# Pacing of the Pool engine's indirect row gathers in the edge and message stage

A Trainium2 kernel in raw Bass, reviewed for correctness before it was run.

## The reference

~~~python
import numpy as np
import jax
import jax.numpy as jnp
def _softmax(x, axis=-1):
    return jax.nn.softmax(x, axis=axis)
def _gelu(x):
    return jax.nn.gelu(x, approximate=True)
def _silu(x):
    return jax.nn.silu(x)
def _sigmoid(x):
    return jax.nn.sigmoid(x)
def _layernorm(x, axis=-1, eps=1e-05):
    m = jnp.mean(x, axis=axis, keepdims=True)
    v = jnp.var(x, axis=axis, keepdims=True)
    return (x - m) / jnp.sqrt(v + eps)
def _scatter_add(tgt, idx, src, axis=0):
    return tgt.at[idx].add(src)
def _segment_sum(src, seg, n):
    return jax.ops.segment_sum(src, seg, n)
kernel_name = 'mk_gnn_resnorm_d2_gnn_r8_ce1a88'
def setup_inputs(seed: int=0):
    np.random.seed(seed)
    _w = jnp.asarray
    def _rec_inputs():
        import jax
        import jax.numpy as jnp
        _gk = jax.random.key(seed)
        x = -0.0003713 + 1 * jax.random.normal(jax.random.fold_in(_gk, 1), (6250, 256), jnp.float32)
        _s = jax.random.randint(jax.random.fold_in(_gk, 2), (100000,), 0, 6250, jnp.int32)
        _d = jax.random.randint(jax.random.fold_in(_gk, 3), (100000,), 0, 6250, jnp.int32)
        _loop = jnp.arange(6250, dtype=jnp.int32)
        src = jnp.concatenate([_s, _d, _loop])
        dst = jnp.concatenate([_d, _s, _loop])
        _o = jnp.argsort(dst, stable=True)
        src = src[_o]
        dst = dst[_o]
        edge_attr_128 = -0.000128692 + 0.999872 * jax.random.normal(jax.random.fold_in(_gk, 12), (206250, 128), jnp.float32)
        edge_attr_64 = -5.3897e-05 + 0.999841 * jax.random.normal(jax.random.fold_in(_gk, 13), (206250, 64), jnp.float32)
        return (x, src, dst, edge_attr_128, edge_attr_64)
    x, src, dst, edge_attr_128, edge_attr_64 = _rec_inputs()
    def _L0_gnn_setup():
        import jax, jax.numpy as jnp
        import numpy as np
        N_NODES = 6250
        N_EDGES = 50000
        D_NODE = 256
        D_EDGE = 64
        LN_EPS = 1e-06
        def _layer_norm(x, scale, bias):
            mu = jnp.mean(x, axis=-1, keepdims=True)
            var = jnp.mean(jnp.square(x - mu), axis=-1, keepdims=True)
            return (x - mu) * jax.lax.rsqrt(var + LN_EPS) * scale + bias
        def _glorot(key, shape):
            fan_in, fan_out = shape
            std = jnp.sqrt(2.0 / (fan_in + fan_out))
            return std * jax.random.normal(key, shape, dtype=jnp.float32)
        def _relu_mlp_skip(x, Ws, bs):
            n = len(Ws)
            for i, (W, b) in enumerate(zip(Ws, bs)):
                y = x @ W + b
                if i < n - 1:
                    y = jax.nn.relu(y)
                x = x + y if y.shape[-1] == x.shape[-1] else y
            return x
        key = jax.random.key(seed)
        ks = jax.random.split(key, 10)
        inp = {'nodes': jax.random.normal(ks[0], (N_NODES, D_NODE), dtype=jnp.float32), 'edges': jax.random.normal(ks[1], (N_EDGES, D_EDGE), dtype=jnp.float32), 'senders': jax.random.randint(ks[2], (N_EDGES,), 0, N_NODES, dtype=jnp.int32), 'receivers': jax.random.randint(ks[3], (N_EDGES,), 0, N_NODES, dtype=jnp.int32), 'W_message': _glorot(ks[4], (D_NODE + D_EDGE, D_NODE)), 'mlp_W0': _glorot(ks[5], (D_NODE, D_NODE)), 'mlp_b0': jnp.zeros((D_NODE,), jnp.float32), 'mlp_W1': _glorot(ks[6], (D_NODE, D_NODE)), 'mlp_b1': jnp.zeros((D_NODE,), jnp.float32), 'mlp_W2': _glorot(ks[7], (D_NODE, D_NODE)), 'mlp_b2': jnp.zeros((D_NODE,), jnp.float32), 'ln_aggr_scale': jnp.ones((D_NODE,), jnp.float32), 'ln_aggr_bias': jnp.zeros((D_NODE,), jnp.float32), 'ln_out_scale': jnp.ones((D_NODE,), jnp.float32), 'ln_out_bias': jnp.zeros((D_NODE,), jnp.float32)}
        return inp
    _L0_gnn_all = _L0_gnn_setup()
    _L0_gnn_in = {k: v for k, v in _L0_gnn_all.items() if k in ('W_message', 'mlp_W0', 'mlp_b0', 'mlp_W1', 'mlp_b1', 'mlp_W2', 'mlp_b2', 'ln_aggr_scale', 'ln_aggr_bias', 'ln_out_scale', 'ln_out_bias')}
    del _L0_gnn_all
    def _L1_gnn_setup():
        import jax, jax.numpy as jnp
        import numpy as np
        SLOPE = 0.2
        N_NODES = 1250
        N_EDGES = 40000
        D_NODE = 256
        D_EDGE = 128
        D_HID = 256
        key = jax.random.key(seed)
        ks = jax.random.split(key, 10)
        node_features = jax.random.normal(ks[0], (N_NODES, D_NODE), dtype=jnp.float32)
        edge_features = jax.random.normal(ks[1], (N_EDGES, D_EDGE), dtype=jnp.float32)
        edge_index = jax.random.randint(ks[2], (2, N_EDGES), 0, N_NODES, dtype=jnp.int64)
        def lin(k, fan_in, fan_out):
            lim = 1.0 / np.sqrt(fan_in)
            kw, kb = jax.random.split(k)
            W = jax.random.uniform(kw, (fan_in, fan_out), minval=-lim, maxval=lim, dtype=jnp.float32)
            b = jax.random.uniform(kb, (fan_out,), minval=-lim, maxval=lim, dtype=jnp.float32)
            return (W, b)
        w_W, w_b = lin(ks[3], D_NODE, D_HID)
        ew_W, ew_b = lin(ks[4], D_EDGE, D_HID)
        a_W, a_b = lin(ks[5], 3 * D_HID, 1)
        return {'node_features': node_features, 'edge_features': edge_features, 'edge_index': edge_index, 'w_W': w_W, 'w_b': w_b, 'ew_W': ew_W, 'ew_b': ew_b, 'a_W': a_W, 'a_b': a_b}
    _L1_gnn_all = _L1_gnn_setup()
    _L1_gnn_in = {k: v for k, v in _L1_gnn_all.items() if k in ('w_W', 'w_b', 'ew_W', 'ew_b', 'a_W', 'a_b')}
    del _L1_gnn_all
    return {'x': x, 'src': src, 'dst': dst, 'edge_attr_128': edge_attr_128, 'edge_attr_64': edge_attr_64, 'L0_gnn_W_message': _L0_gnn_in['W_message'], 'L0_gnn_mlp_W0': _L0_gnn_in['mlp_W0'], 'L0_gnn_mlp_b0': _L0_gnn_in['mlp_b0'], 'L0_gnn_mlp_W1': _L0_gnn_in['mlp_W1'], 'L0_gnn_mlp_b1': _L0_gnn_in['mlp_b1'], 'L0_gnn_mlp_W2': _L0_gnn_in['mlp_W2'], 'L0_gnn_mlp_b2': _L0_gnn_in['mlp_b2'], 'L0_gnn_ln_aggr_scale': _L0_gnn_in['ln_aggr_scale'], 'L0_gnn_ln_aggr_bias': _L0_gnn_in['ln_aggr_bias'], 'L0_gnn_ln_out_scale': _L0_gnn_in['ln_out_scale'], 'L0_gnn_ln_out_bias': _L0_gnn_in['ln_out_bias'], 'L1_gnn_w_W': _L1_gnn_in['w_W'], 'L1_gnn_w_b': _L1_gnn_in['w_b'], 'L1_gnn_ew_W': _L1_gnn_in['ew_W'], 'L1_gnn_ew_b': _L1_gnn_in['ew_b'], 'L1_gnn_a_W': _L1_gnn_in['a_W'], 'L1_gnn_a_b': _L1_gnn_in['a_b']}
def reference(x, src, dst, edge_attr_128, edge_attr_64, L0_gnn_W_message, L0_gnn_mlp_W0, L0_gnn_mlp_b0, L0_gnn_mlp_W1, L0_gnn_mlp_b1, L0_gnn_mlp_W2, L0_gnn_mlp_b2, L0_gnn_ln_aggr_scale, L0_gnn_ln_aggr_bias, L0_gnn_ln_out_scale, L0_gnn_ln_out_bias, L1_gnn_w_W, L1_gnn_w_b, L1_gnn_ew_W, L1_gnn_ew_b, L1_gnn_a_W, L1_gnn_a_b):
    import jax
    import jax.numpy as jnp
    def _L0_gnn_ref(nodes, edges, senders, receivers, W_message, mlp_W0, mlp_b0, mlp_W1, mlp_b1, mlp_W2, mlp_b2, ln_aggr_scale, ln_aggr_bias, ln_out_scale, ln_out_bias):
        import jax, jax.numpy as jnp
        import numpy as np
        N_NODES = 6250
        N_EDGES = 50000
        D_NODE = 256
        D_EDGE = 64
        LN_EPS = 1e-06
        def _layer_norm(x, scale, bias):
            mu = jnp.mean(x, axis=-1, keepdims=True)
            var = jnp.mean(jnp.square(x - mu), axis=-1, keepdims=True)
            return (x - mu) * jax.lax.rsqrt(var + LN_EPS) * scale + bias
        def _glorot(key, shape):
            fan_in, fan_out = shape
            std = jnp.sqrt(2.0 / (fan_in + fan_out))
            return std * jax.random.normal(key, shape, dtype=jnp.float32)
        def _relu_mlp_skip(x, Ws, bs):
            n = len(Ws)
            for i, (W, b) in enumerate(zip(Ws, bs)):
                y = x @ W + b
                if i < n - 1:
                    y = jax.nn.relu(y)
                x = x + y if y.shape[-1] == x.shape[-1] else y
            return x
        total_nodes = nodes.shape[0]
        sender_features = nodes[senders]
        msg_in = jnp.concatenate([sender_features, edges], axis=-1)
        messages = msg_in @ W_message
        agg = jax.ops.segment_sum(messages, receivers, num_segments=total_nodes)
        h = _layer_norm(jax.nn.relu(agg) + nodes, ln_aggr_scale, ln_aggr_bias)
        nodes_out = _relu_mlp_skip(h, [mlp_W0, mlp_W1, mlp_W2], [mlp_b0, mlp_b1, mlp_b2])
        nodes_new = _layer_norm(nodes + nodes_out, ln_out_scale, ln_out_bias)
        return nodes_new
    def _L1_gnn_ref(node_features, edge_features, edge_index, w_W, w_b, ew_W, ew_b, a_W, a_b):
        import jax, jax.numpy as jnp
        import numpy as np
        SLOPE = 0.2
        N_NODES = 1250
        N_EDGES = 40000
        D_NODE = 256
        D_EDGE = 128
        D_HID = 256
        N = node_features.shape[0]
        lrelu = lambda x: jax.nn.leaky_relu(x, negative_slope=SLOPE)
        h = lrelu(node_features @ w_W + w_b)
        edge_h = lrelu(edge_features @ ew_W + ew_b)
        tgt = edge_index[0]
        nbr = edge_index[1]
        h_i = h[tgt]
        h_j = h[nbr]
        e_ij = jnp.concatenate([h_i, h_j, edge_h], axis=-1) @ a_W + a_b
        seg_max = jax.ops.segment_max(e_ij, tgt, num_segments=N)
        ex = jnp.exp(e_ij - seg_max[tgt])
        seg_sum = jax.ops.segment_sum(ex, tgt, num_segments=N)
        alpha = ex / seg_sum[tgt]
        msg = alpha * h_j
        out = jax.ops.segment_sum(msg, tgt, num_segments=N)
        return lrelu(out)
    edge_index = jnp.stack([src, dst])
    x = _layernorm(x + _L0_gnn_ref(x, edge_attr_64, src, dst, L0_gnn_W_message, L0_gnn_mlp_W0, L0_gnn_mlp_b0, L0_gnn_mlp_W1, L0_gnn_mlp_b1, L0_gnn_mlp_W2, L0_gnn_mlp_b2, L0_gnn_ln_aggr_scale, L0_gnn_ln_aggr_bias, L0_gnn_ln_out_scale, L0_gnn_ln_out_bias), axis=-1)
    x = _layernorm(x + _L1_gnn_ref(x, edge_attr_128, edge_index, L1_gnn_w_W, L1_gnn_w_b, L1_gnn_ew_W, L1_gnn_ew_b, L1_gnn_a_W, L1_gnn_a_b), axis=-1)
    return x
_drawn_inputs = setup_inputs
def setup_inputs(seed=0):
    import zlib
    import numpy as np
    out = dict(_drawn_inputs(seed))
    spreads = {'L0_gnn_mlp_b0': (0.0, 0.276),
     'L0_gnn_mlp_b1': (0.0, 0.342),
     'L0_gnn_mlp_b2': (0.0, 0.336),
     'L0_gnn_ln_aggr_scale': (1.0, 0.2),
     'L0_gnn_ln_aggr_bias': (0.0, 0.1),
     'L0_gnn_ln_out_scale': (1.0, 0.2),
     'L0_gnn_ln_out_bias': (0.0, 0.1)}
    factors = {'edge_attr_128': 6.929, 'L1_gnn_ew_W': 7.481, 'L1_gnn_ew_b': 37.354, 'L1_gnn_a_W': 5.187}
    for name, (base, spread) in spreads.items():
        noise = np.random.default_rng([zlib.crc32(name.encode()), seed]).standard_normal(out[name].shape)
        drawn = base * np.exp(spread * noise) if base else spread * noise
        out[name] = jnp.asarray(drawn.astype(out[name].dtype))
    for name, factor in factors.items():
        out[name] = (out[name] * factor).astype(out[name].dtype)
    return out
~~~

## The kernel before

This version passed the check below.

Parts that the change does not touch are left out, as marked.

~~~python
from contextlib import ExitStack
import concourse.bass as bass
from concourse import mybir
ALU = mybir.AluOpType
ACT = mybir.ActivationFunctionType
F32 = mybir.dt.float32
BF16 = mybir.dt.bfloat16
I32 = mybir.dt.int32
U32 = mybir.dt.uint32
U16 = mybir.dt.uint16
AX = mybir.AxisListType
P = 128
GROUPS = (7, 7, 7, 7, 6)
TURN = len(GROUPS)
CH = sum(GROUPS)
TOFF = tuple(sum(GROUPS[:u]) for u in range(TURN))
L = 16
U = 2
TILES = L * U
EB = 4
SUMS = (5, 5, 5, 4, 4, 4, 4, 4)
HR = 4
SA = sum(SUMS)
NB_SUMS = len(SUMS)
SLOPE = 0.2
LN_EPS = 1e-6
RES_EPS = 1e-5
MASKED = -1e38
WHOLE = 12582912.0
LOWEST = -1e37
# ... lines 31 to 39 left out
def build(nc, a, n_nodes, n_edges):
    z = sizes(n_nodes, n_edges)
    NT, NB, GP, RT, EP, NPM, NCH = (z[n] for n in ("tiles", "blocks", "gp", "rec_tiles", "passes", "most_passes", "chunks"))
    USED, NTA = z["used"], z["sum_tiles"]
    NH = NB + 1
    D = a["x"].shape[1]
    DE0 = a["edge64"].shape[2]
    W0 = D + DE0
    KC = D // P
    HW = D + 2
    NS = NT // L
    NCK = z["block_chunks"]
    LAST_ROWS = n_nodes - (NB - 1) * P
    RC = -(-(RT + P) // P)
    SPAN = RC * P * P
    DUMP = RT * P
    FAR = 4096.0
    DST = 1 << (NB * P - 1).bit_length()
    NBP = NB + NB % 2
# ... lines 59 to 61 left out
    EIGHT = 8
    assert NB < EIGHT * EIGHT and NS <= P
    AT_ONCE = P // (2 * EIGHT)
    PIECE = 512 // (AT_ONCE * EIGHT)
    PIECE_TILES = PIECE * L
    PIECES = [(g, min(PIECE, NS - g)) for g in range(0, NS, PIECE)]
    CELL_BANKS = 7
    nodetab = nc.dram_tensor("nodetab", [NH * P, HW], F32, kind="Internal").ap()
    C = -(-(NPM + 1) // P)
    tab_rows = nc.dram_tensor("tab_rows", [3, C * P], I32, kind="Internal").ap()
    base_rows = nc.dram_tensor("base_rows", [P, C * 2], BF16, kind="Internal").ap()
    x1_rows = nc.dram_tensor("x1_rows", [NH * P, D], F32, kind="Internal").ap()
    recs = nc.dram_tensor("recs", [2 * SPAN, 1], F32, kind="Internal").ap()
    with ExitStack() as top:
        def sb(name, shape, dt=F32, ctx=top):
            return ctx.enter_context(nc.sbuf_tensor(name, shape, dt))
        def sem(name, ctx=top):
            return ctx.enter_context(nc.semaphore(name))
# ... lines 80 to 85 left out
        def stage_sem(name):
            return nc.alloc_semaphore(name=name)
        pairs = [top.enter_context(nc.psum_tensor(f"bank{i}", [P, 1024], F32)) for i in range(4)]
# ... lines 89 to 151 left out
        with ExitStack() as ctx:
# ... lines 153 to 246 left out
            W_LOADS = 1 + 3 + 6 + 1 + KC * 5 + 1 + 3
# ... lines 248 to 285 left out
            @block.gpsimd
            def _(pool):
                nc.gpsimd.iota(iota_i[:], pattern=[[1, P]], base=0, channel_multiplier=0).then_inc(iota_done, 1)
                nc.gpsimd.iota(lane_i[:], pattern=[[1, 1]], base=0, channel_multiplier=1).then_inc(iota_done, 1)
# ... lines 290 to 296 left out
                nc.gpsimd.memset(cells[:], 0.0).then_inc(cleared, 1)
                pool.wait_ge(cand_ready, 1)
                nc.gpsimd.partition_all_reduce(best[:].rearrange("p a b -> p (a b)"), cand[:].rearrange("p a b -> p (a b)"),
                                               P, bass.bass_isa.ReduceOp.max).then_inc(best_ready, 1)
# ... lines 301 to 459 left out
                link(v.tensor_reduce(tile_p[:], jumped[:], AX.X, ALU.add))
                link(v.scalar_tensor_tensor(tile_p[:], pass_n[:], float(SA), tile_p[:], ALU.mult, ALU.add))
                link(v.tensor_scalar(tables_p[:, 1, :], tile_p[:], begin[:, 0:1], float(USED), ALU.add, ALU.min))
                link(v.tensor_copy(tables_p[:, 0, :], block_p[:, 1, :]))
                link(v.memset(block_i[:, 0:1], float(NB)))
                v.tensor_scalar(tables_p[:, 2, :], pass_n[:], float(EP + 1), None, ALU.min).then_inc(tables_ready, 1)
                pieces(7)
                link(v.tensor_scalar(base_p[:, :, 0], block_p[:, 1, :], float(P), None, ALU.mult))
                link(v.tensor_scalar(tile_p[:], pass_n[:], -1.0, None, ALU.add))
                link(v.tensor_tensor(past_p[:], tile_p[:].unsqueeze(2).to_broadcast(wide), ends, ALU.is_ge))
                link(v.tensor_reduce(block_p[:, 0, :], past_p[:], AX.X, ALU.add))
                v.tensor_tensor(base_p[:, :, 1], block_p[:, 1, :], block_p[:, 0, :], ALU.is_equal).then_inc(tables_ready, 1)
                pieces(*range(8, len(PIECES)))
                dve.wait_ge(weights_in, W_LOADS * 16)
                link(v.tensor_scalar(b_low[:], b_mlp[:, 0:2, :], -1.0, None, ALU.mult))
                link(v.tensor_tensor_reduce(junk[:], w_edge[:, 0:D], a_edge[:], 1.0, 0.0, ALU.mult, ALU.add,
                                            w_edge[:, D:D + 1]))
                link(v.tensor_scalar(a_relu[:, 0:D], a_edge[:], 1.0 - SLOPE, None, ALU.mult))
                link(v.memset(a_relu[:, D:D + 1], 1.0))
                link(v.memset(a_relu[:, D + 1:D + 2], -1.0))
                link(v.tensor_copy(b_edge[:, 0:D], ew_b[:]))
                link(v.tensor_tensor_reduce(junk[:], ew_b[:], a_edge[:], 1.0, 0.0, ALU.mult, ALU.add,
                                            b_edge[:, D:D + 1]))
                link(v.tensor_scalar(w_edge[:, D:D + 1], w_edge[:, D:D + 1], SLOPE, None, ALU.mult))
                link(v.tensor_scalar(b_edge[:, D:D + 1], b_edge[:, D:D + 1], SLOPE, None, ALU.mult))
                for t in (w_edge, b_edge):
                    link(v.tensor_scalar(t[:, D + 1:D + 2], t[:, D:D + 1], -1.0, None, ALU.mult))
                dve.wait_ge(placed, 1)
                link(v.tensor_copy(cnt_p[:], banks[7][:, 0:NS]))
                link(v.tensor_reduce(tot_p[:], cnt_p[:], AX.X, ALU.add))
                v.tensor_scalar(diag[:, 0:NB], ident[:, 0:NB], tot_p[:, 0:1], None, ALU.mult).then_inc(tot_ready, 1)
                dve.wait_ge(tot_row, 1)
                link(v.tensor_scalar(cnt[:, 0:NB], banks[0][:, 0:NB], float(P - 1), None, ALU.add))
                dve.wait_ge(cnt_turned, 1)
                link(v.tensor_reduce(most_g[0:NS, :], banks[1][0:NS, 0:NB], AX.X, ALU.max))
                v.tensor_scalar(diag_g[0:NS, :], ident[0:NS, 0:NS], most_g[0:NS, 0:1], None, ALU.mult).then_inc(most_ready, 1)
                link(v.tensor_copy(cnt_i[:, 0:NB], cnt[:, 0:NB]))
                link(v.tensor_scalar(cnt_i[:, 0:NB], cnt_i[:, 0:NB], P.bit_length() - 1, None, ALU.logical_shift_right))
                link(v.tensor_copy(cnt[:, 0:NB], cnt_i[:, 0:NB]))
                link(v.tensor_scalar(cnt[:, 0:NB], cnt[:, 0:NB], 1.0 / CH, (CH - 1) / (2.0 * CH), ALU.mult, ALU.add))
                link(v.tensor_scalar(cnt[:, 0:NB], cnt[:, 0:NB], WHOLE, None, ALU.add))
                link(v.tensor_scalar(cnt[:, 0:NB], cnt[:, 0:NB], -WHOLE, 1.0, ALU.add, ALU.max))
                link(v.tensor_tensor_scan(cum[:, 0:NB], cnt[:, 0:NB], zrow[:, 0:NB], 0.0, ALU.add, ALU.add))
                link(v.tensor_tensor(diag[:, 0:NB], ident[:, 0:NB], cum[:, 0:NB], ALU.mult))
                link(v.tensor_reduce(end_col[:], diag[:, 0:NB], AX.X, ALU.add))
                v.tensor_scalar(past[:], gnum_c[:, 0:NCK + 1], end_col[:, 0:1], None, ALU.is_ge).then_inc(counts_ready, 1)
                link(v.tensor_tensor(first[:, 0:NB], cum[:, 0:NB], cnt[:, 0:NB], ALU.subtract))
                link(v.scalar_tensor_tensor(first[:, 0:NB], first[:, 0:NB], float(CH), iota_h[:, 0:NB], ALU.mult, ALU.add))
                link(v.tensor_tensor(diag[:, 0:NB], first[:, 0:NB], pick[:], ALU.mult))
                link(v.tensor_reduce(start_p[:], diag[:, 0:NB], AX.X, ALU.add))
                link(v.tensor_scalar(start_p[:], start_p[:], float(P), upper_half[:, 0:1], ALU.mult, ALU.add))
                link(v.memset(has[:], 0.0))
                link(v.tensor_tensor_scan(pos[:], cnt_p[:], has[:], start_p[:, 0:1], ALU.add, ALU.add))
                link(v.tensor_tensor(pos[:], pos[:], cnt_p[:], ALU.subtract))
                link(v.tensor_scalar(at_rel[:], pos[:], dump[:, 0:1], None, ALU.subtract))
                link(v.tensor_scalar(has[:], cnt_p[:], 0.0, None, ALU.is_gt))
                link(v.tensor_tensor(pos[:], at_rel[:], has[:], ALU.mult))
                link(v.tensor_scalar(at_all[:, U:NS + U], pos[:], dump[:, 0:1], None, ALU.add))
                link(v.tensor_copy(at_all[:, 0:U], dump[:].to_broadcast([P, U])))
                dve.wait_ge(most_row, 1)
                link(v.tensor_scalar(most[:], banks[3][:, 0:NS], float(P - 1), None, ALU.add))
                link(v.tensor_copy(q_end[:], most[:]))
                link(v.tensor_scalar(q_end[:], q_end[:], 7, None, ALU.logical_shift_right))
                link(v.tensor_scalar(most[:], q_end[:], 1.0, None, ALU.max))
                link(v.memset(has[:], 0.0))
                link(v.tensor_tensor_scan(q_cum[:], most[:], has[:], 0.0, ALU.add, ALU.add))
                link(v.tensor_copy(q_end[:], q_cum[:]))
                link(v.tensor_tensor(most[:], q_cum[:], most[:], ALU.subtract))
                link(v.tensor_copy(q_start[:], most[:]))
                link(v.tensor_scalar(over[:], q_cum[:, NS - 1:NS], float(NS), None, ALU.is_gt))
                link(v.tensor_scalar(left[:], cnt_p[:], over[:, 0:1], None, ALU.mult))
                link(v.tensor_scalar(redo[:], over[:], float(NS - 1), 1.0, ALU.mult, ALU.add))
                dve.wait_ge(sums_ready, 1)
                link(v.tensor_copy(block_c[:], banks[2][:, 0:NCK + 1]))
                link(v.tensor_scalar(c_turns[:, 0:1], cum[:, NB - 1:NB], 2.0, None, ALU.max))
                link(v.tensor_scalar(c_turns[:, 1:2], cum[:, NB - 1:NB], 2.0, -1.0, ALU.max, ALU.add))
                link(v.tensor_copy(c_block[:], block_c[:]))
                link(v.scalar_tensor_tensor(c_tile[:], gnum_c[:, 0:NCK + 1], float(CH), block_c[:], ALU.mult, ALU.add))
                link(v.memset(c_go[:, 0:1], 0.0))
                link(v.tensor_tensor(c_go[:, 1:NCK + 1], block_c[:, 1:NCK + 1], block_c[:, 0:NCK], ALU.is_equal))
                link(v.tensor_scalar(c_low[:], c_go[:], 1.0, -LOWEST, ALU.subtract, ALU.mult))
                link(v.tensor_scalar(block_c[:], block_c[:], float(P), float(LAST_ROWS), ALU.mult, ALU.add))
                link(v.tensor_scalar(c_tail[:], block_c[:], float(n_nodes - (P - LAST_ROWS)), None, ALU.min))
        with ExitStack() as ctx:
            rows = sb("rows", [P, SA, W0], F32, ctx)
            hot = [sb(f"hot{u}", [P, max(SUMS), P], F32, ctx) for u in range(HR)]
            picked = [sb(f"picked{j}", [P, max(SUMS)], I32, ctx) for j in range(NB_SUMS)]
            rel = sb("rel", [P, SA], F32, ctx)
            base_cur = sb("base_cur", [P, 1], F32, ctx)
            go = sb("go", [P, 1], F32, ctx)
            feats = sb("feats", [P, 2 * EB * P], F32, ctx)
            unused = sb("unused", [P, EB, D + 2], BF16, ctx)
            r_cur = sb("r_cur", [P, TILES], F32, ctx)
            fold = sb("fold", [P, U, L // 2, NBP], BF16, ctx)
            starts = sb("starts", [P, U, NBP], BF16, ctx)
            not_after = sb("not_after", [P, L, L], BF16, ctx)
            parts = sb("parts", [P, TILES, NBP + L], BF16, ctx)
            HALF = (NBP + L) // 2
            half = sb("half", [P, TILES, HALF], BF16, ctx)
            assert HALF % 2 == 1
            few = sb("few", [P, TILES, HALF // 2 + 1], BF16, ctx)
            hb = sb("hb", [P, TILES, NBP], BF16, ctx)
            rank = sb("rank", [P, TILES], BF16, ctx)
            rank_two = sb("rank_two", [P, TILES, 2], BF16, ctx)
            key_two = sb("key_two", [P, 3, TILES, 2], BF16, ctx)
            r_two = sb("r_two", [P, 3, TILES, 2], BF16, ctx)
            slot = sb("slot", [P, TILES, P], BF16, ctx)
            tagged = sb("tagged", [P, TILES, 3, 2, NBP], BF16, ctx)
            sorted_bf = sb("sorted_bf", [P, 3, N2], BF16, ctx)
            r_rest = sb("r_rest", [P, TILES], F32, ctx)
            out_rows = [sb(f"out_rows{u}", [P, P], F32, ctx) for u in range(U)]
            at_now = [sb(f"at_now{u}", [P, 1], I32, ctx) for u in range(U)]
            x_blk = sb("x_blk", [P, D], F32, ctx)
            s_cur = sb("s_cur", [P, W0], F32, ctx)
            s_t = sb("s_t", [P, (KC + 1) * P], F32, ctx)
            u_n = sb("u_n", [P, D], F32, ctx)
            u2 = sb("u2", [P, D], F32, ctx)
            stats = sb("stats", [P, 6], F32, ctx)
            mv = sb("mv", [P, 2], F32, ctx)
            rstd = sb("rstd", [P, 1], F32, ctx)
            std = sb("std", [P, 1], F32, ctx)
            eps = [sb(f"eps{n}", [P, 1], F32, ctx) for n in range(3)]
            h_t = sb("h_t", [P, KC, P], F32, ctx)
            lifted = s_t[:, 0:KC * P].rearrange("p (c n) -> p c n", c=KC)
            x1_cur = u_n
            x1_t = h_t
            tab = sb("tab", [P, HW], F32, ctx)
            p_cur = sb("p_cur", [P, 1], F32, ctx)
            dve_done = sem("dve_done2", ctx)
            f_in = [sem(f"f_in{k}", ctx) for k in range(2)]
            x_in = [sem(f"x_in{j}", ctx) for j in range(NB_SUMS)]
            e_in = [sem(f"e_in{j}", ctx) for j in range(NB_SUMS)]
            o = {n: sem(n, ctx) for n in (
                "y_ready", "logit_ready", "hb_ready", "tri_ready", "tri_kept", "paired", "looked", "halved", "ranked",
                "slot_ready", "tagged_ready", "sorted", "rows_ready", "at_ready", "summed", "hot_ready",
                "picked_ready", "tot_ready", "base_ready", "rel_ready", "go_ready", "keys_ready", "folded", "packed", "turned", "parts_ready", "seeded", "primed")}
            rows_out = sem("rows_out", ctx)
            nx = {n: sem("n_" + n, ctx) for n in (
                "x", "s", "sps", "st", "agg", "h0", "h0ps", "h0t", "y0", "y1", "y2", "lift0", "lift1",
                "res0", "res1", "res2", "back", "x1", "x1ps", "x1t", "hid", "tab", "tab_out", "x1_out", "dve", "p", "var", "std", "root")}
            block = ctx.enter_context(nc.Block())
            TR, ND, YT = banks[7][:, 0:(KC + 1) * P], banks[7][:, 0:D], banks[7][:, D:2 * D]
            TRI = banks[4][:, 0:N2]
            LOGITS = (banks[0], banks[1], banks[2], banks[3], banks[6])
            RING = [b for many in (5, 4, 5, 4, 5, 4, 5) for b in range(many)]
            assert len(RING) == TILES
            SINCE = [next(n for n in range(1, TILES + 1) if RING[(kk - n) % TILES] == RING[kk]) for kk in range(TILES)]
            def logits_of(kk):
                return LOGITS[RING[kk % TILES]][:, 0:D + 2]
            SORT, TURNED, S_PS = banks[4][:, 0:3 * N2], banks[4][0:N2, 3 * N2:3 * N2 + P], banks[5][:, 0:W0]
            assert 3 * N2 + P <= 512
            Y0, LOG0, SUM0 = 2 * EB, max(n - kk for kk, n in enumerate(SINCE)), NB_SUMS
            STARTS = [sum(SUMS[:j]) for j in range(NB_SUMS)]
            BATCH = [j for j, n in enumerate(SUMS) for _ in range(n)]
            FIRST, LAST = 3, 30
            SUM_AT = [FIRST + s * (LAST - FIRST + 1) // SA for s in range(SA)]
            def count_of(eng):
                return eng.value_load(passes[0:1, 0:1], min_val=EP, max_val=NPM - 1)
            def block_at(eng, p):
                return eng.value_load(block_i[:, bass.ds(p, 1)], min_val=0, max_val=NB)
            def tile_at(eng, p):
                return eng.value_load(tile_i[:, bass.ds(p, 1)], min_val=0, max_val=USED)
            def edges_at(eng, p):
                return eng.value_load(edges_i[:, bass.ds(p, 1)], min_val=0, max_val=EP + 1)
            @block.sync
            def _(sp):
                def load_x(p):
                    sp.wait_ge(nx["x1"], p)
                    d = block_at(sp, p)
                    sp.dma_start(x_blk[:], a["x"][bass.ds(d * P, P), :]).then_inc(nx["x"], 16)
                n = count_of(sp)
                with passes_of(sp, 0, n) as p:
                    e = edges_at(sp, p)
                    t0 = tile_at(sp, p)
                    for c in range(TILES // EB):
                        sp.wait_ge(o["y_ready"], p * TILES + (c * EB - EB + Y0))
                        sp.dma_start(feats[:, c % 2 * EB * P:(c % 2 + 1) * EB * P],
                                     a["edge128"][:, bass.ds(e * (TILES * P) + c * EB * P, EB * P)]).then_inc(f_in[c % 2], 16)
                        j, at = c, STARTS[c]
                        sp.wait_ge(o["summed"], p * NB_SUMS + (j + 1))
                        sp.dma_start(rows[:, at:at + SUMS[j], D:W0], a["edge64"][:, bass.ds(t0 + at, SUMS[j]), :]).then_inc(e_in[j], 16)
                        if c == 0:
                            load_x(p)
                load_x(n)
                wait_alone(sp, (nx["tab_out"], n * 16 + 16))
            @block.gpsimd
            def _(pool):
                p_ = nc.gpsimd
                def write(p, u):
                    wait_alone(pool, (o["rows_ready"], p * U + (u + 1)), (o["at_ready"], p * U + (u + 1)), (rows_out, p * (U * 16) + u * 16))
                    pool.indirect_dma_start(out=recs, out_offset=bass.IndirectOffsetOnAxis(ap=at_now[u][0:N2, :].bitcast(U32), axis=0),
                                            in_=out_rows[u][0:N2, :], in_offset=None).then_inc(rows_out, 16)
                def gathers(p, *batches):
                    for j in batches:
                        wait_alone(pool, (o["picked_ready"], p * NB_SUMS + (j + 1)), (o["summed"], p * NB_SUMS + (j + 1)))
                        for s in range(SUMS[j]):
                            pool.indirect_dma_start(
                                out=rows[:, STARTS[j] + s, 0:D], out_offset=None, in_=a["x"],
                                in_offset=bass.IndirectOffsetOnAxis(ap=picked[j][:, s:s + 1].bitcast(U32), axis=0),
                            ).then_inc(x_in[j], 16)
                for u in range(U):
                    p_.memset(out_rows[u][:], 0.0).then_inc(o["rows_ready"], 1)
                n = count_of(pool)
                with passes_of(pool, 0, n) as p:
                    gathers(p, 0)
                    write(p, 0)
                    gathers(p, 1, 2)
                    write(p, 1)
                    gathers(p, 3, 4, 5, 6, 7)
                for m in range(2):
                    for u in range(U):
                        write(n + m, u)
                pool.wait_ge(rows_out, n * (U * 16) + 2 * U * 16)
            @block.tensor
            def _(pe):
                mm = nc.tensor.matmul
                def edge(p, kk):
                    c = kk // EB
                    if kk % EB == 0:
                        pe.wait_ge(f_in[c % 2], p * (TILES // EB // 2 * 16) + (c // 2 + 1) * 16)
                    if kk % 2 == 0:
                        pe.wait_ge(o["seeded"], p * TILES + (kk + 2))
                    y = logits_of(kk)
                    f0 = kk % (2 * EB)
                    mm(y, feats[:, f0 * P:(f0 + 1) * P], w_edge[:], start=False, stop=True, skip_group_check=True
                       ).then_inc(o["y_ready"], 1)
                def add_rows(p, kk):
                    for s in range(SA):
                        if SUM_AT[s] != kk:
                            continue
                        j = BATCH[s]
                        if s == 0:
                            pe.wait_ge(nx["s"], p + 1)
                        if s == STARTS[j]:
                            size = SUMS[j] * 16
                            pe.wait_ge(x_in[j], p * size + size)
                            pe.wait_ge(e_in[j], p * 16 + 16)
                            pe.wait_ge(o["hot_ready"], p * NB_SUMS + (j + 1))
                        ins = mm(S_PS, hot[j % HR][:, s - STARTS[j], :], rows[:, s, :], start=(s == 0), stop=(s == SA - 1),
                                 skip_group_check=True)
                        if s == STARTS[j] + SUMS[j] - 1:
                            ins.then_inc(o["summed"], 1)
                def triangle(p):
                    pe.wait_ge(o["tot_ready"], p + 1)
                    pe.wait_ge(o["packed"], p * U + 1)
                    for n in range(2):
                        ins = mm(TRI, below_bf[:], fold[:, :, n, :], start=(n == 0), stop=(n == 1))
                    ins.then_inc(o["tri_ready"], 1)
                def sort(w, u, tiles, last=False):
                    if tiles[0] == 0:
                        if u == 0:
                            pe.wait_ge(o["slot_ready"], w * 4 + 4)
                            pe.wait_ge(o["tagged_ready"], w + 1)
                        pe.wait_ge(o["rows_ready"], w * U + (u + U))
                        if u == 1 and not last:
                            pe.wait_ge(o["tri_kept"], w + 1)
                    for t in tiles:
                        at = u * L + t
                        ins = mm(SORT, slot[:, at, :], tagged[:, at, :, :, :].rearrange("p n f b -> p (n f b)"), start=(t == 0),
                                 stop=(t == L - 1), skip_group_check=True)
                    if tiles[-1] == L - 1:
                        ins.then_inc(o["sorted"], 1)
                def turn_rows(w, u):
                    pe.wait_ge(o["packed"], w * U + (u + 1))
                    for n in range(3):
                        ins = mm(TURNED, sorted_bf[:, n, :], ident_bf[:], start=(n == 0), stop=(n == 2), skip_group_check=True)
                    ins.then_inc(o["turned"], 1)
                def turn_s(d):
                    pe.wait_ge(nx["s"], d + 1)
                    for c in range(KC):
                        nc.tensor.transpose(TR[:, c * P:(c + 1) * P], s_cur[:, c * P:(c + 1) * P], ident[:])
                    nc.tensor.transpose(TR[0:DE0, KC * P:(KC + 1) * P], s_cur[:, D:W0], ident[:]).then_inc(nx["sps"], 1)
                def messages(d):
                    pe.wait_ge(nx["st"], d + 1)
                    for c in range(KC):
                        mm(ND[:, 0:D], s_t[:, c * P:(c + 1) * P], w_msg[:, c, :], start=(c == 0), stop=False)
                    mm(ND[:, 0:D], s_t[0:DE0, KC * P:(KC + 1) * P], w_msg[0:DE0, KC, :], start=False,
                       stop=True).then_inc(nx["agg"], 1)
                def turn(out, src, done):
                    for c in range(KC):
                        ins = nc.tensor.transpose(out[:, c * P:(c + 1) * P], src(c), ident[:])
                    ins.then_inc(nx[done], 1)
                def layer(n, before):
                    def fn(d):
                        pe.wait_ge(nx[before], d + 1)
                        for m in range(KC):
                            for c in range(KC):
                                ins = mm(YT[:, m * P:(m + 1) * P], w_mlp[:, n, c, m * P:(m + 1) * P], h_t[:, c, :],
                                         start=(c == 0), stop=(c == KC - 1))
                        ins.then_inc(nx[f"y{n}"], 1)
                    return fn
                def turn_h0(d):
                    pe.wait_ge(nx["h0"], d + 1)
                    turn(YT, lambda c: u_n[:, c * P:(c + 1) * P], "h0ps")
                def back(d):
                    pe.wait_ge(nx["res2"], d + 1)
                    turn(ND, lambda c: h_t[:, c, :], "back")
                def turn_x1(d):
                    pe.wait_ge(nx["x1"], d + 1)
                    turn(YT, lambda c: x1_cur[:, c * P:(c + 1) * P], "x1ps")
                def hidden(d):
                    pe.wait_ge(nx["x1t"], d + 1)
                    for c in range(KC):
                        ins = mm(ND[:, 0:D], x1_t[:, c, :], w_node[:, c, :], start=(c == 0), stop=(c == KC - 1))
                    ins.then_inc(nx["hid"], 1)
                node = {3: turn_s, 5: messages, 10: turn_h0, 12: layer(0, "h0t"), 15: layer(1, "res0"), 18: layer(2, "res1"), 21: back,
                        28: turn_x1, 30: hidden}
                def body(p):
                    for kk in range(TILES):
                        edge(p, kk)
                        add_rows(p, kk)
                        for u, first in enumerate((4, 12)):
                            if first <= kk < first + 4:
                                sort(p, u, tuple(range((kk - first) * 4, (kk - first) * 4 + 4)))
                        if kk == 9:
                            triangle(p)
                        if kk in (9, 17):
                            turn_rows(p, (9, 17).index(kk))
                        if kk in node:
                            node[kk](p)
                for bank in LOGITS:
                    ins = mm(bank[:, 0:D + 2], ones[:], w_edge[:], start=True, stop=True)
                ins.then_inc(o["primed"], 1)
                n = count_of(pe)
                with passes_of(pe, 0, n) as p:
                    body(p)
                steps = [node[kk] for kk in sorted(node)]
                steps[0](n)
                steps[1](n)
                sort(n, 0, tuple(range(L)), last=True)
                steps[2](n)
                turn_rows(n, 0)
                steps[3](n)
                sort(n, 1, tuple(range(L)), last=True)
                steps[4](n)
                turn_rows(n, 1)
                for step in steps[5:]:
                    step(n)
            @block.scalar
            def _(act):
                s = nc.scalar
                AHEAD = 3
                def seed(p, kk):
                    act.wait_ge(o["logit_ready"], p * TILES + (kk - SINCE[kk % TILES] + 1 + LOG0))
                    s.copy(logits_of(kk), b_edge[:]).then_inc(o["seeded"], 1)
                def keep_triangle(p):
                    act.wait_ge(o["tri_ready"], p + 1)
                    act.wait_ge(o["turned"], p * U + 1)
                    s.copy(starts[:].rearrange("p u b -> p (u b)"), TRI).then_inc(o["tri_kept"], 1)
                def place(w, u, e):
                    act.wait_ge(rows_out, w * (U * 16) + (u + 1) * 16)
                    s.copy(at_now[u][:], at_all[:, bass.ds(e * U + u, 1)]).then_inc(o["at_ready"], 1)
# ... lines 812 to 815 left out
                def pick(p, j, tile):
                    if not isinstance(p, int):
                        act.wait_ge(o["summed"], p * NB_SUMS + (j + 1))
                    s.copy(picked[j][:, 0:SUMS[j]], src_i[:, bass.ds(tile + STARTS[j], SUMS[j])]).then_inc(o["picked_ready"], 1)
                SUM_KK = [SUM_AT[at] for at in STARTS]
                pick_at = {(SUM_KK[j + 1] + 2 if j + 1 < NB_SUMS else TILES - 1): j for j in range(NB_SUMS)}
# ... lines 822 to 914 left out
            def _(dve):
# ... lines 916 to 963 left out
                SLOT_TILES = TILES // 4
# ... lines 965 to 1003 left out
                def one_hot(p, j):
                    if not isinstance(p, int):
                        dve.wait_ge(o["summed"], p * NB_SUMS + (j - HR + 1 + SUM0))
                    shape = [P, SUMS[j], P]
                    at = STARTS[j]
                    v.tensor_tensor(hot[j % HR][:, 0:SUMS[j], :], iota[:].unsqueeze(1).to_broadcast(shape),
                                    rel[:, at:at + SUMS[j]].unsqueeze(2).to_broadcast(shape), ALU.is_equal).then_inc(o["hot_ready"], 1)
                def take_sums(p):
                    dve.wait_ge(o["summed"], p * NB_SUMS + (NB_SUMS + SUM0))
# ... lines 1013 to 1015 left out
                NDV = 16
# ... lines 1017 to 1077 left out
                SUM_KK = [SUM_AT[s] for s in STARTS]
# ... lines 1079 to 1158 left out
        with ExitStack() as ctx:
# ... lines 1160 to 1185 left out
            TRI, SORT = banks[6][:, 0:NB], banks[4][0:N2, 0:P]
# ... lines 1187 to 1195 left out
            def _(dve):
                v = nc.vector
                NG_STEPS = 8
# ... lines 1199 to 1261 left out
            @block.gpsimd
            def _(pool):
                p = nc.gpsimd
                def group(g):
                    lo = pool.value_load(q_start[0:1, bass.ds(g, 1)], min_val=0, max_val=NS * (L + 1))
                    p.tensor_copy(rel[:], at_rel[:, bass.ds(g, 1)]).then_inc(place_step, 1)
                    p.tensor_copy(rem[:], left[:, bass.ds(g, 1)]).then_inc(place_step, 1)
                    wait_alone(pool, (place_step, g * 2 + lo * 6 + 2))
                def again(q, g):
                    def step(n, ins):
                        ins.then_inc(place_step, 1)
                        wait_alone(pool, (place_step, g * 2 + q * 6 + (2 + n)))
                    step(1, p.tensor_scalar(any_left[:], rem[:], 0.0, None, ALU.is_gt))
                    step(2, p.tensor_tensor(at_f[:], rel[:], any_left[:], ALU.mult))
# ... lines 1276 to 1278 left out
                    step(6, p.tensor_copy(at_now[:], at_f[:]))
                    wait_alone(pool, (rows_ready, q + 2))
                    pool.indirect_dma_start(out=recs, out_offset=bass.IndirectOffsetOnAxis(ap=at_now[0:N2, :].bitcast(U32), axis=0),
                                            in_=out_rows[0:N2, :], in_offset=None).then_inc(again_out, 16)
                    wait_alone(pool, (again_out, q * 16 + 16))
                    pool.sem_inc(sent, 1)
                pool.sem_inc(sent, 1)
                n = pool.value_load(redo[0:1, 0:1], min_val=1, max_val=NS)
                with pool.Fori(0, n) as g:
                    lo = pool.value_load(q_start[0:1, bass.ds(g, 1)], min_val=0, max_val=NS * (L + 1))
                    hi = pool.value_load(q_end[0:1, bass.ds(g, 1)], min_val=1, max_val=NS * (L + 1))
                    group(g)
                    with pool.Fori(lo, hi) as q:
                        again(q, g)
        mid.close()
        with ExitStack() as ctx:
# ... lines 1295 to 1322 left out
            T_PS, M_PS, O_PS = pairs[0:2], banks[4:6], banks[6:8]
            PIECE = min(4, RC)
# ... lines 1325 to 1328 left out
            CHUNKS = [(0, 0, PIECE), (1, 0, PIECE)] + [(n, c, min(4, RC - c)) for n in range(2) for c in range(PIECE, RC, 4)]
# ... lines 1330 to 1353 left out
            BEST, NEW, REST, DIAG = (4, 1), (4, 2), (4, 3), (4, 4)
# ... lines 1355 to 1415 left out
            @block.gpsimd
            def _(pool):
                n = count_of(pool)
                with passes_of(pool, 0, n) as i:
                    for u in range(TURN):
                        for k in range(GROUPS[u]):
                            wait_alone(pool, (idx_in[u], i * 16 + 16), (summed[u], i))
                            pool.indirect_dma_start(
                                out=nbr[:, TOFF[u] + k, :], out_offset=None, in_=nodetab,
                                in_offset=bass.IndirectOffsetOnAxis(ap=nbr_idx[u][:, k:k + 1].bitcast(U32), axis=0),
# ... lines 1426 to 1495 left out
            def _(dve):
# ... lines 1497 to 1556 left out
                NBENT = 7
# ... lines 1558 to 1636 left out
def kernel(**inputs):
# ... lines 1638 to 1643 left out
    a = {k: nc.dram_tensor(f"in_{k}", v.shape, mybir.dt.from_np(v.dtype), kind="ExternalInput").ap()
         for k, v in arrays.items()}
    a["out"] = nc.dram_tensor("out", inputs["x"].shape, F32, kind="ExternalOutput").ap()
# ... lines 1647 to 1650 left out
~~~

## The change

The change bounds how many of the 35 indirect gathers per pass the Pool queue keeps outstanding. A new constant `IN_FLIGHT = 2` sets the depth. Before each gather, a helper `landed` waits on the existing per-batch semaphore `x_in[j]` for the gather issued two places earlier, also across batch boundaries. The gathered data, destinations and consumers stay as they were.

~~~diff
--- before.py
+++ after.py
@@ -611,8 +611,9 @@
             Y0, LOG0, SUM0 = 2 * EB, max(n - kk for kk, n in enumerate(SINCE)), NB_SUMS
             STARTS = [sum(SUMS[:j]) for j in range(NB_SUMS)]
             BATCH = [j for j, n in enumerate(SUMS) for _ in range(n)]
             FIRST, LAST = 3, 30
+            IN_FLIGHT = 2
             SUM_AT = [FIRST + s * (LAST - FIRST + 1) // SA for s in range(SA)]
             def count_of(eng):
                 return eng.value_load(passes[0:1, 0:1], min_val=EP, max_val=NPM - 1)
             def block_at(eng, p):
@@ -648,12 +649,18 @@
                 def write(p, u):
                     wait_alone(pool, (o["rows_ready"], p * U + (u + 1)), (o["at_ready"], p * U + (u + 1)), (rows_out, p * (U * 16) + u * 16))
                     pool.indirect_dma_start(out=recs, out_offset=bass.IndirectOffsetOnAxis(ap=at_now[u][0:N2, :].bitcast(U32), axis=0),
                                             in_=out_rows[u][0:N2, :], in_offset=None).then_inc(rows_out, 16)
+                def landed(p, s):
+                    j = BATCH[s]
+                    pool.wait_ge(x_in[j], p * (SUMS[j] * 16) + (s - STARTS[j] + 1) * 16)
                 def gathers(p, *batches):
                     for j in batches:
                         wait_alone(pool, (o["picked_ready"], p * NB_SUMS + (j + 1)), (o["summed"], p * NB_SUMS + (j + 1)))
                         for s in range(SUMS[j]):
+                            before = STARTS[j] + s - IN_FLIGHT
+                            if before >= 0:
+                                landed(p, before)
                             pool.indirect_dma_start(
                                 out=rows[:, STARTS[j] + s, 0:D], out_offset=None, in_=a["x"],
                                 in_offset=bass.IndirectOffsetOnAxis(ap=picked[j][:, s:s + 1].bitcast(U32), axis=0),
                             ).then_inc(x_in[j], 16)
~~~

## The check

The check is the build for the chip, then a run in the instruction-level simulator with its race detector on. The run must end, and the outputs must be finite and agree with the reference within bounds. The ways it can end:

A. it passes
B. a data race: two accesses to the same memory (SBUF, PSUM or DRAM) that nothing orders, a PSUM bank conflict among them
C. a semaphore race: a wait that different increments can meet, or an increment or clear that is not ordered with a wait and can change what the wait sees
D. deadlock or hang: instructions wait on each other for ever, whether the build finds the cycle, the simulator stops, or the run times out
E. NaN or inf turns up in an output or on the way
F. wrong values: finite, but they differ from the reference by more than the check allows
G. a read of memory that was never written or still holds another tile's data, or an access out of bounds
H. the build refuses the kernel: no space, an operand or instruction that the hardware rules do not allow, or a check of the builder such as low-precision accumulation
I. the chip stops the program with an error

## The review, before the run

**Data in `rows`.** The gathers write `rows[:, STARTS[j] + s, 0:D]`, and the tensor engine reads them in `add_rows`. That read still waits for the whole batch: `pe.wait_ge(x_in[j], p * size + size)`, with `size = SUMS[j] * 16`. The number of gathers and their `.then_inc(x_in[j], 16)` are unchanged, so the batch total is still 80 or 64 per pass. Reuse in the next pass is still held by `(o["summed"], p * NB_SUMS + (j + 1))`. The columns `D:W0` come from the sync queue on `e_in[j]` and are untouched. No new data race is visible, and the values cannot change.

**Indices.** `before = STARTS[j] + s - IN_FLIGHT` is a global gather number, and `landed` maps it back with `BATCH[s]` and `STARTS[j]`. `SUMS` totals 35 and `BATCH` has 35 entries. For `s = 0, 1` of batch 0 the wait is skipped. At the first gather of batch 1, `before` is 3, giving `x_in[0] >= 80p + 64`. At the second it is 4, giving `80p + 80`. The thresholds are never above what has been issued.

**Deadlock.** Every `landed` wait names a gather already issued by the same engine, and those DMAs need nothing further from Pool. The `write` calls between batches keep their order. There is no cycle.

**Meaning of the new waits.** This is the place that deserves the least trust. Before the change, `x_in[j]` was only waited on at the batch total, when every increment that could have been issued was needed. Now Pool waits on intermediate values while two gathers share the semaphore.

Take pass 0, batch 0. Gathers 0 and 1 are issued with no wait between them, and both add 16 to `x_in[0]`. Before gather 2 the wait is `x_in[0] >= 16`. Up to 32 can arrive by then, and nothing orders gather 0's increments before gather 1's. Gather 1 finishing first satisfies the wait. So do 10 engine completions from one gather and 6 from the other.

The Trainium skill's page "DMA: Bandwidth & Descriptors" describes this case. Engines finish independently, one queue does not order completion, and a wait for 16·(k+1) can pass on a later DMA's increments. It asks for one semaphore per in-flight slot.

The same happens before gather 3 (`>= 32`, three issued, the last two possibly open) and gather 4 (`>= 48`, four issued). A batch of five has three such waits and a batch of four has two, which makes 19. The first gather of batches 1 to 7 waits for one gather less than the previous batch's total, which adds 7. So 26 of the 33 new waits per pass are ambiguous. Only the 7 waits at a batch's second gather name a full total.

The surrounding code avoids this pattern. `f_in` is split into two semaphores for its two buffers. `x_in` and `e_in` have one semaphore per batch. `write` waits out `rows_out` before each new scatter, so only one is ever open.

No data depends on an early pass of these waits, so the outputs would probably be right. A race detector that judges semaphores would still object, because different increments can meet the wait. The remaining doubt is whether the simulator treats DMAs of one Pool queue as completing in order; if it does, the version passes.

**Build.** The new wait uses `pool.wait_ge` with a loop expression where neighbouring code uses `wait_alone`, whose body is not shown. `pool.wait_ge(rows_out, n * (U * 16) + 2 * U * 16)` shows that a register-valued wait builds on Pool. A small risk over registers or fused waits stays. No shapes, dtypes, PSUM banks or space change.

**Numerics and uninitialised reads.** Nothing here changes.

Chances: A 0.21, B 0.02, C 0.70, D 0.02, E 0.005, F 0.01, G 0.005, H 0.025, I 0.005.

Forecast: C.

## The result

The version failed with a semaphore race.

~~~text
SemaphoreRace: Pool (I-1105) waits for semaphore $104 x_in0 >= 16, which can be met by Pool (I-1095) (incremented it to 16) and also by Pool (I-1098) (incremented it to 32): on hardware the wait may pass after either.
~~~

## The repair

A later version passed the same check. Against the failing version:

~~~diff
--- before.py
+++ after.py
@@ -602,23 +602,23 @@
             TRI = banks[4][:, 0:N2]
             LOGITS = (banks[0], banks[1], banks[2], banks[3], banks[6])
             RING = [b for many in (5, 4, 5, 4, 5, 4, 5) for b in range(many)]
             assert len(RING) == TILES
             SINCE = [next(n for n in range(1, TILES + 1) if RING[(kk - n) % TILES] == RING[kk]) for kk in range(TILES)]
             def logits_of(kk):
                 return LOGITS[RING[kk % TILES]][:, 0:D + 2]
             SORT, TURNED, S_PS = banks[4][:, 0:3 * N2], banks[4][0:N2, 3 * N2:3 * N2 + P], banks[5][:, 0:W0]
             assert 3 * N2 + P <= 512
-            Y0, LOG0, SUM0 = 2 * EB, max(n - kk for kk, n in enumerate(SINCE)), NB_SUMS
+            Y0, LOG0, SUM0 = TILES, max(n - kk for kk, n in enumerate(SINCE)), NB_SUMS
             STARTS = [sum(SUMS[:j]) for j in range(NB_SUMS)]
             BATCH = [j for j, n in enumerate(SUMS) for _ in range(n)]
             FIRST, LAST = 3, 30
-            IN_FLIGHT = 2
+            GATHER_AT = [11 + s * (TILES - 1) // SA for s in range(SA)]
             SUM_AT = [FIRST + s * (LAST - FIRST + 1) // SA for s in range(SA)]
             def count_of(eng):
                 return eng.value_load(passes[0:1, 0:1], min_val=EP, max_val=NPM - 1)
             def block_at(eng, p):
                 return eng.value_load(block_i[:, bass.ds(p, 1)], min_val=0, max_val=NB)
             def tile_at(eng, p):
                 return eng.value_load(tile_i[:, bass.ds(p, 1)], min_val=0, max_val=USED)
             def edges_at(eng, p):
                 return eng.value_load(edges_i[:, bass.ds(p, 1)], min_val=0, max_val=EP + 1)
@@ -644,28 +644,23 @@
                 load_x(n)
                 wait_alone(sp, (nx["tab_out"], n * 16 + 16))
             @block.gpsimd
             def _(pool):
                 p_ = nc.gpsimd
                 def write(p, u):
                     wait_alone(pool, (o["rows_ready"], p * U + (u + 1)), (o["at_ready"], p * U + (u + 1)), (rows_out, p * (U * 16) + u * 16))
                     pool.indirect_dma_start(out=recs, out_offset=bass.IndirectOffsetOnAxis(ap=at_now[u][0:N2, :].bitcast(U32), axis=0),
                                             in_=out_rows[u][0:N2, :], in_offset=None).then_inc(rows_out, 16)
-                def landed(p, s):
-                    j = BATCH[s]
-                    pool.wait_ge(x_in[j], p * (SUMS[j] * 16) + (s - STARTS[j] + 1) * 16)
                 def gathers(p, *batches):
                     for j in batches:
                         wait_alone(pool, (o["picked_ready"], p * NB_SUMS + (j + 1)), (o["summed"], p * NB_SUMS + (j + 1)))
                         for s in range(SUMS[j]):
-                            before = STARTS[j] + s - IN_FLIGHT
-                            if before >= 0:
-                                landed(p, before)
+                            wait_alone(pool, (o["y_ready"], p * TILES + GATHER_AT[STARTS[j] + s]))
                             pool.indirect_dma_start(
                                 out=rows[:, STARTS[j] + s, 0:D], out_offset=None, in_=a["x"],
                                 in_offset=bass.IndirectOffsetOnAxis(ap=picked[j][:, s:s + 1].bitcast(U32), axis=0),
                             ).then_inc(x_in[j], 16)
                 for u in range(U):
                     p_.memset(out_rows[u][:], 0.0).then_inc(o["rows_ready"], 1)
                 n = count_of(pool)
                 with passes_of(pool, 0, n) as p:
                     gathers(p, 0)
~~~

## Which parts matter

Each of these was run through the same check:

- only the part of the repair at lines 611 to 611 (from `Y0, LOG0, SUM0 = 2 * EB, max(n - kk for kk, n in enumerate(SINCE)), NB`) of the failing version: failed with a semaphore race, as before
- the repair without its part at lines 611 to 611 (from `Y0, LOG0, SUM0 = 2 * EB, max(n - kk for kk, n in enumerate(SINCE)), NB`) of the failing version: deadlocked ("DeadlockException: Deadlock detected! / simulate(): machine quiescent with 8 timeline(s) still parked — deadlock: /   core 0 I-1119: parked on SemWait { wait: SyncWait { sync_type: semaphore, id: 120, ant_name: Some("y_ready"), wait_mode: sem_ge_reg, wait_value: None, wait_reg: Some("Pool_tmp_1114") }, receive_overhead_ns: 8 }")
- the repair without its part at lines 653 to 655 (from `def landed(p, s):`) of the failing version: passed the check

## Why

**The fault.** It is the new call `landed(p, before)`, which makes Pool wait on an intermediate value of `x_in[j]` while later gathers on the same semaphore are already out.

In pass 0, batch 0, `before = STARTS[j] + s - IN_FLIGHT` is -2 and -1 for the first two gathers. Both are therefore issued without a `landed` wait, and each carries `.then_inc(x_in[j], 16)` on `x_in[0]`. For the third gather `before` is 0, and the helper waits for `0 * 80 + (0 - 0 + 1) * 16 = 16`. By then 32 can arrive.

Only pass 0 gives the threshold 16. The tool's I-1105 is therefore this wait, and I-1095 and I-1098 are the two gathers in front of it. Nothing orders one gather's completion before the other's, so either can meet the wait. This is what the tool reports.

The message names one place, but the pattern is general. A gather at position `i >= 2` of a batch waits for `(i - 1) * 16` above the pass base after `i * 16` has been issued. That makes 3 waits in each batch of five and 2 in each batch of four, 19 in all. The first gather of batches 1 to 7 waits one gather short of the previous batch's total, which adds 7. Only the 7 waits at a batch's second gather name a full total.

**What the repair does.** It deletes the `before`/`landed` call and puts `wait_alone(pool, (o["y_ready"], p * TILES + GATHER_AT[STARTS[j] + s]))` in its place. After that, only the tensor engine's full-total wait on `x_in[j]` remains in the printed lines. The version before the change had exactly these gathers without the calls, and it passed. Removing the calls is thus what ends the race.

This is a cure, because no ambiguous wait on `x_in` is left. It gives up the original bound, however. `y_ready` counts edge matmuls, so the gathers are spread over compute progress, and how many are in flight is no longer tested.

**The part runs.**
- `Y0 = TILES` alone still failed with the race. By itself it does not remove it.
- The repair without that line deadlocked. `Y0` appears to be a starting credit on `y_ready`, added in lines left out. The sync engine's first wait, `c * EB - EB + Y0`, is 4 before any feature load, so something other than a matmul must meet it.
- Keeping the definition of `landed` while dropping its call passed. Deleting lines 653 to 655 is tidying.

**The deadlock by count.** On Pool, the wait of gather `s = 3` stands before its DMA. Its threshold is `11 + 3 * 31 // 35 = 13`. On the tensor engine, `edge(0, 3)` comes first, then `add_rows(0, 3)`, which waits for `x_in[0] >= 80`, and `edge(0, 4)` only after that.

With a credit of 8, `y_ready` stops at 8 + 4 = 12. Pool needs the fifth matmul, and the tensor engine needs all five gathers. With a credit of 32, the five thresholds of batch 0 (at most 14) are met at once. The last gather's 41 needs 9 matmuls of the pass, well before its batch is read at `kk = 27`.

**Not settled.** The deadlock message shows Pool parked on `y_ready` but not the value, so 13 against 12 is a count, not a reading. Whether the new pacing helps speed is not shown. Giving each in-flight gather its own semaphore, which would keep a true bound of two, was not run.

## On a chip

The wait could pass on a chip before the gather it names has landed, as the Trainium skill's page "DMA: Bandwidth & Descriptors" describes for two DMAs that share a semaphore. In the printed code no data rests on it, because `add_rows` still waits for the whole batch with `pe.wait_ge(x_in[j], p * size + size)`. The harm would be that the limit of two gathers in flight is not kept, rather than wrong values.

## The review in hindsight

The review was right and placed the fault where the tool found it. The deciding step was to compare the threshold with what could already have been issued: "Before gather 2 the wait is `x_in[0] >= 16`. Up to 32 can arrive by then, and nothing orders gather 0's increments before gather 1's." It then separated this from data safety, which kept it away from B and F.

Its count of 26 ambiguous waits out of 33 agrees with the arithmetic. One phrase is loose: before gather 3 it says "the last two possibly open". By its own argument the earlier wait proves nothing about gather 0, so any of the three may still be open.

## What to carry to other kernels

When a change adds a wait on a semaphore that several DMAs increment, compare the threshold with the total that can have been issued before the wait passes. If that is more than the threshold asks for, and the later DMAs were issued without first waiting for the earlier ones, the wait does not say which DMA has landed, even when one queue issued them all. Wait for the full total, or give each in-flight slot its own semaphore. When pacing moves to another engine's counter, count the credit on that counter against what that engine itself waits for: here the same waits deadlocked with the old `Y0` and passed with the larger one.
